# A change to a kernel

A Trainium2 kernel in raw Bass. Each change is traced through the code before it is run; then its result is given, and at the end why.

## The inputs

From the reference program:

~~~python
kernel_name = 'mk_hybrid_d2_jaxref_r8_d2ea3f'
~~~

The reference program's inputs, by name, type and shape:

~~~text
L0_attn_a_x: float32 [8, 256, 128]
L0_attn_a_W_dq: float32 [32, 128]
L0_attn_a_W_uq: float32 [128, 32]
L0_attn_a_W_dkv: float32 [32, 128]
L0_attn_a_W_uk: float32 [128, 32]
L0_attn_a_W_uv: float32 [128, 32]
L0_attn_a_W_o: float32 [128, 128]
L0_attn_b_Wq: float32 [128, 128]
L0_attn_b_bq: float32 [128]
L0_attn_b_Wk: float32 [128, 128]
L0_attn_b_bk: float32 [128]
L0_attn_b_Wv: float32 [128, 128]
L0_attn_b_bv: float32 [128]
L0_attn_b_Wf: float32 [16, 128]
L0_attn_b_bf: float32 [16]
L0_attn_b_Wo: float32 [128, 128]
L0_attn_b_bo: float32 [128]
L0_ffn_w_gate: float32 [352, 128]
L0_ffn_w_up: float32 [352, 128]
L0_ffn_w_down: float32 [128, 352]
L1_attn_a_lmlg: float32 [128]
L1_attn_a_theta: float32 [128]
L1_attn_a_last_conv_init: float32 [128]
L1_attn_b_w_qkv: float32 [128, 3072]
L1_attn_b_w_gate: float32 [128, 1024]
L1_attn_b_w_out: float32 [1024, 128]
L1_ffn_wqkv: float32 [2, 128, 1536]
L1_ffn_q_scale: float32 [2, 64]
L1_ffn_k_scale: float32 [2, 64]
L1_ffn_wo: float32 [2, 512, 128]
L1_ffn_ln_g: float32 [2, 128]
L1_ffn_ln_b: float32 [2, 128]
L1_ffn_w1: float32 [2, 128, 682]
L1_ffn_b1: float32 [2, 682]
L1_ffn_w2: float32 [2, 341, 128]
L1_ffn_b2: float32 [2, 128]
~~~

## The kernel

This version passes the check below. Parts that the changes do not touch are left out, as marked.

~~~python
from contextlib import ExitStack
import numpy as np
import concourse.bass as bass
from concourse import mybir
F32 = mybir.dt.float32
BF16 = mybir.dt.bfloat16
U32 = mybir.dt.uint32
ALU = mybir.AluOpType
ACT = mybir.ActivationFunctionType
AX = mybir.AxisListType
P = 128
NB = 8
NT = 2
T = NT * P
C = 128
# ... lines 16 to 22 left out
AH, AHD, KVL, QL = 16, 8, 32, 32
# ... lines 24 to 28 left out
FH, FHD = 8, 64
F_UNITS = 6
HID = 341
FCH = 114
FROWS = [FCH, FCH, HID - 2 * FCH]
# ... lines 34 to 40 stand in the diff
                 (f"ln_g{_l}", 1), (f"ln_b{_l}", 1), (f"b1_{_l}", 6), (f"b2_{_l}", C)]
G_LAYOUT = [("wqkvG", 3 * LH * LHD), ("wgG", LH * LHD), ("woG", 8 * C)]
def pack_views(tensor, layout):
    views, at = {}, 0
# ... lines 45 to 56 left out
COUNTS = {
# ... lines 58 to 64 left out
    "ffn4": {
        "dve_chain": 14, "quant_chain": 9, "var_ready": 1, "rstd_ready": 1, "xh_ready": 1,
        "xq_ready": 1, "xT_psum": 1, "xT_ready": 1, "gu_ready": NT, "silu_ready": NT, "h_ready": NT,
        "hq_ready": 1, "hqT_psum": NT, "hqT_ready": NT, "down_ready": 1, "down_used": 1,
    },
    "forget": {
        "dve_chain": 21, "var_ready": 1, "rstd_ready": 1, "xh_ready": 1,
        "stage_ready": 1, "xT_psum": 1, "xT_ready": 1, "c_proj": NT, "c_act": NT, "c_y": 1,
        "yT_psum": 1, "yT_ready": 1, "down_ready": 1, "down_used": 1,
# ... lines 74 to 80 stand in the diff
        "yT_psum": NT, "yT_ready": NT, "down_ready": 1, "down_used": 1, "shift_done": 32,
    },
    "mlp": {
        "dve_chain": 9, "hvar_ready": 1, "hrstd_ready": 1, "hn_ready": 1, "xT_psum": 1, "xT_ready": 1,
        "ag_ready": NCH, "gelu_ready": NCH, "f_ready": NCH, "down_ready": 1, "down_used": 1,
    },
    "lin": {
        "dve_chain": 5 + 2 * GROUPS, "var_ready": 1, "rstd_ready": 1, "xh_ready": 1,
        "stage_ready": 1, "xT_psum": 1, "xT_ready": 1, "p_ready": 16, "p_used": 16, "phi_done": 8,
        "lin_s": LH, "lin_st": LH, "lin_av": GROUPS, "lin_y": GROUPS,
        "yT_psum": 4, "yT_ready": 4, "down_ready": 1, "down_used": 1,
    },
}
COUNTS["mlp_last"] = dict(COUNTS["mlp"], dve_chain=15, var_ready=1, rstd_ready=1, xh_ready=1)
# ... lines 95 to 101 stand in the diff
CREDITS = {"xT_ready": 1, "misc_used": 1, "exp_ready": 4, "pt_ready": 2, "pt_copied": 2,
           "pv_done": 2, "o_used": 1, "h_ready": 2, "down_used": 1, "hqT_psum": 1,
           "shift_done": 16, "f_ready": 3, "p_used": 4, "phi_done": 2, "lin_st": 2, "lin_av": 2, "lin_y": 2}
NAMES = sorted({n for c in COUNTS.values() for n in c})
class Val:
    def __init__(self, sems, plan, at_stage):
        self.sems, self.counts = sems, COUNTS[plan[at_stage]]
        self.base = {n: CREDITS.get(n, 0) + NB * sum(COUNTS[k].get(n, 0) for k in plan[:at_stage])
                     for n in NAMES}
    def at(self, name, i, k):
        assert self.base[name] + k > 0 or (isinstance(i, int) and i * self.counts[name] + self.base[name] + k > 0), (name, k)
        return i * self.counts.get(name, 0) + self.base[name] + k
    def before(self, name):
        return self.base[name]
class Chain:
    def __init__(self, eng, val, name, i):
        self.eng, self.val, self.name, self.i, self.n = eng, val, name, i, 0
    def mark(self, ins):
        self.n += 1
        ins.then_inc(self.val.sems[self.name], 1)
        return self.n
    def wait(self, n):
        self.eng.wait_ge(self.val.sems[self.name], self.val.at(self.name, self.i, n))
    def link(self, ins):
        self.wait(self.mark(ins))
    def close(self):
        want = self.val.counts.get(self.name, 0)
        assert self.n == want, (self.name, self.n, want)
def build(nc, x, out, consts, w, plan):
    with ExitStack() as ctx:
        def sb(name, shape, dt=F32):
            return ctx.enter_context(nc.sbuf_tensor(name, shape, dt))
        sems = {n: ctx.enter_context(nc.semaphore(n)) for n in NAMES}
# ... lines 135 to 138 left out
        bank = [ctx.enter_context(nc.psum_tensor(f"bank{n}", [P, 512], F32)) for n in range(8)]
# ... lines 140 to 170 left out
        X = sb("X", [P, NB, NT, C])
# ... lines 172 to 182 left out
        ident = sb("ident", [P, P])
        identb = sb("identb", [P, P], BF16)
        masks = tmp["masks"]
        maskb = sb("maskb", [P, 2, 512], BF16)
# ... lines 187 to 195 left out
        nmax = sb("nmax", [P, A_UNITS, 4])
        prob = sb("prob", [P, 2, 512])
# ... lines 198 to 222 left out
        f_at = pack_views(packF, F_LAYOUT)
# ... lines 224 to 226 left out
        hT = sb("hT", [P, T])
        sq = tmp["sq"]; ssq = sb("ssq", [P, NT, 16, 1]); inv = sb("inv", [P, NT, 16, 1])
        t1 = tmp["t1"]; t2 = tmp["t2"]
        qk = sq
        qTF = tmp["qTF"]; vF = sb("vF", [P, NT, FH * FHD])
        denF = sb("denF", [P, NT, FH, 1]); rdenF = sb("rdenF", [P, NT, FH, 1])
        yF = tmp["yF"]; yTF = tmp["yTF"]
        nmaxF = sb("nmaxF", [P, F_UNITS, 4])
# ... lines 235 to 242 left out
        keysZ = tmp["keysG"]
# ... lines 244 to 262 left out
        layer = [sum(k == "win" for k in plan[:n + 1]) % 2 ^ 1 for n in range(len(plan))]
# ... lines 264 to 269 left out
        def _(sp):
            credit(sp, "shift_done")
            sp.dma_start(X[:], x).then_inc(x_loaded, 16)
            sp.wait_ge(setup_pool, 1)
            for dst, src in weight_loads:
                sp.dma_start(dst[:] if not isinstance(dst, bass.AP) else dst, src).then_inc(w_loaded, 16)
            for n, kind in enumerate(plan):
                if kind == "conv":
                    sp.wait_ge(sems["xh_ready"], vals[n - 2].at("xh_ready", NB - 1, 1))
# ... lines 279 to 282 left out
                with sp.Fori(0, NB) as i:
                    sp.wait_ge(sems["shift_done"], v.at("shift_done", i, 0))
                    sp.sem_inc(shift_started, 1)
                    sp.wait_ge(sems["down_used"], v.at("down_used", i, 1))
# ... lines 287 to 290 left out
            with sp.Fori(0, NB) as i:
                sp.wait_ge(sems["xh_ready"], v.at("xh_ready", i, 1))
                sp.sem_inc(shift_started, 1)
                sp.dma_start(out[:, bass.ds(i, 1)], X[:, bass.ds(i, 1)]).then_inc(out_stored, 16)
            sp.wait_ge(out_stored, 16 * NB)
        @block.gpsimd
        def _(pool):
# ... lines 298 to 305 left out
            pool.memset(hT[:], 0.0).then_inc(setup_pool, 1)
# ... lines 307 to 309 left out
            for n, kind in enumerate(plan):
                v = vals[n]
                if kind == "conv":
                    pool.wait_ge(setup_dve, N_SETUP)
                    pool.wait_ge(setup_act, 4)
                    pool.memset(keysZ[:], 0.0).then_inc(setup_pool, 1)
                if "lin" in plan[n + 1:n + 2]:
                    pool.wait_ge(sems["down_used"], v.before("down_used"))
                    pool.memset(keysZ[:, 4:8], 0.0).then_inc(setup_pool, 1)
# ... lines 319 to 321 left out
                def stage_copy(i):
                    ready = ANNOUNCES.get(plan[n - 1], "xh_ready")
                    pool.wait_ge(sems[ready], vals[n - 1].at(ready, i, 1))
                    pool.wait_ge(sems["xT_ready"], v.at("xT_ready", i, 0))
# ... lines 326 to 335 stand in the diff
                    if kind == "win":
                        rope_pool(i)
# ... lines 338 to 340 left out
                    if kind not in ("win", "mlp"):
                        rstd_of_batch(i)
        @block.vector
        def _(dve):
            def settle():
                dve.memset(scratch[:], 0.0)
            def normalise(v, i, ch):
# ... lines 348 to 354 left out
                dve.tensor_scalar(var[:], mv[:, :, 1], EPS, None, ALU.add).then_inc(sems["var_ready"], 1)
                dve.wait_ge(sems["rstd_ready"], v.at("rstd_ready", i, 1))
# ... lines 357 to 365 stand in the diff
                dve.wait_ge(sems["pv_done"], v.at("pv_done", i, u - 1))
                dve.tensor_copy(probT[:, u % 2], bank[4 + u % 2][:]).then_inc(sems["pt_copied"], 1)
            def attn_a(v, i):
                ch = Chain(dve, v, "dve_chain", i)
# ... lines 370 to 376 stand in the diff
                o = bank[7][:, 0:NT * AH * 9].rearrange("p (t h d) -> p t h d", t=NT, d=9)
                ch.link(dve.reciprocal(rden[:], o[:, :, :, 8:9]))
                y = yA[:].rearrange("p t (h d) -> p t h d", d=8)
                ch.mark(dve.tensor_tensor(y[:, 0], o[:, 0, :, 0:8], rden[:, 0].broadcast_to([P, AH, 8]), ALU.mult))
                dve.tensor_tensor(y[:, 1], o[:, 1, :, 0:8], rden[:, 1].broadcast_to([P, AH, 8]), ALU.mult).then_inc(sems["o_used"], 1)
                dve.wait_ge(sems["o_used"], v.at("o_used", i, 1))
                ch.link(dve.tensor_tensor(X[:, i], X[:, i], yA[:], ALU.add))
# ... lines 384 to 406 left out
            def residual(v, i, ch, src):
                dve.wait_ge(sems["down_ready"], v.at("down_ready", i, 1))
                dve.tensor_tensor(X[:, i].rearrange("p t c -> p (t c)"), X[:, i].rearrange("p t c -> p (t c)"),
                                  src, ALU.add).then_inc(sems["down_used"], 1)
                dve.wait_ge(sems["down_used"], v.at("down_used", i, 1))
                normalise(v, i, ch)
            def ffn4_x(v, i, vin):
                ch = Chain(dve, v, "quant_chain", i)
                dve.wait_ge(sems["xh_ready"], vin.at("xh_ready", i, 1))
                dve.wait_ge(sems["xT_ready"], v.at("xT_ready", i, 0))
                quantise([xq[:].rearrange("p (n k) -> p n k", k=FBL)], XH[:, i].rearrange("p t c -> p (t c)"),
                         NT * C // FBL, ch.link).then_inc(sems["xq_ready"], 1)
                ch.close()
            def ffn4_h(v, i, ch):
                for t in range(NT):
                    dve.wait_ge(sems["silu_ready"], v.at("silu_ready", i, t + 1))
                    dve.tensor_tensor(h[:, t], silu[:, t], bank[2 * t + 1][:, 0:FI], ALU.mult).then_inc(sems["h_ready"], 1)
                dve.wait_ge(sems["h_ready"], v.at("h_ready", i, NT))
                dve.wait_ge(sems["hqT_psum"], v.at("hqT_psum", i, 0))
                quantise([hq[:, t, 0:FI].rearrange("p (n k) -> p n k", k=FBL) for t in range(NT)],
                         h[:].rearrange("p t f -> p (t f)"), NT * FI // FBL, ch.link).then_inc(sems["hq_ready"], 1)
            def forget_step(v, s):
# ... lines 429 to 453 left out
                dve.tensor_tensor(yC[:].rearrange("p t (h d) -> p (t h) d", d=8), cnum[:].rearrange("p (c d) -> p c d", d=8),
                                  cden[:].rearrange("p (c o) -> p c o", o=1).broadcast_to([P, hd, 8]), ALU.mult).then_inc(sems["c_y"], 1)
                residual(v, s, ch, bank[3][:, 0:T])
                ch.close()
            def conv_step(v, i, vin):
# ... lines 459 to 461 left out
                ch.mark(dve.tensor_tensor(m2[:], cim[:], s_im[:], ALU.mult))
                ch.mark(dve.tensor_tensor(m3[:], cre[:], s_im[:], ALU.mult))
                ch.link(dve.tensor_tensor(m4[:], cim[:], s_re[:], ALU.mult))
                ch.mark(dve.tensor_tensor(m1[:], m1[:], m2[:], ALU.subtract))
                ch.link(dve.tensor_tensor(s_im[:], m3[:], m4[:], ALU.add))
                ch.link(dve.tensor_tensor(s_re[:], m1[:], XH[:, i], ALU.add))
                ch.link(dve.tensor_tensor(m2[:], s_re[:], XH[:, i], ALU.mult))
# ... lines 469 to 514 stand in the diff
                dve.wait_ge(sems["shift_done"], vin.at("shift_done", i, 32))
                dve.wait_ge(sems["down_used"], vin.at("down_used", i, 1))
                settle()
# ... lines 518 to 525 left out
                dve.tensor_scalar(hvar[:], mv[:, :, 1], EPS, None, ALU.add).then_inc(sems["hvar_ready"], 1)
                dve.wait_ge(sems["hrstd_ready"], v.at("hrstd_ready", i, 1))
                dve.wait_ge(sems["xT_ready"], v.at("xT_ready", i, 0))
# ... lines 529 to 534 left out
                for c in range(NCH):
                    n = FROWS[c]
                    dve.wait_ge(sems["gelu_ready"], v.at("gelu_ready", i, c + 1))
                    dve.scalar_tensor_tensor(ff[0:n, c], bank[c][0:n, 0:T], b1s[0:n, l, c:c + 1], gl[0:n, c], ALU.add,
                                             ALU.mult).then_inc(sems["f_ready"], 1)
                dve.wait_ge(sems["down_ready"], v.at("down_ready", i, 1))
                dve.tensor_tensor(XH[:, i].rearrange("p t c -> p (t c)"), XH[:, i].rearrange("p t c -> p (t c)"),
                                  bank[3][:, 0:T], ALU.add).then_inc(sems["down_used"], 1)
                if last:
                    dve.wait_ge(sems["down_used"], v.at("down_used", i, 1))
# ... lines 545 to 547 left out
            def lin(v, i):
# ... lines 549 to 560 left out
                for s in range(LH + 4):
                    if s < LH:
                        dve.wait_ge(sems["lin_s"], v.at("lin_s", i, s + 1))
                        dve.wait_ge(sems["lin_av"], v.at("lin_av", i, s // 2 - 1))
                        dve.tensor_tensor(ST[:, s % 4], bank[4 + s % 2][:, 0:3 * P], maskG[:], ALU.mult).then_inc(sems["lin_st"], 1)
                    if s >= 4 and s % 2 == 0:
# ... lines 567 to 573 left out
                        for c in range(4):
                            hh, t = 2 * g + c // 2, c % 2
                            cols = slice(LHD * hh, LHD * hh + LHD)
# ... lines 577 to 582 left out
            dve.tensor_copy(identb[:], ident[:]).then_inc(setup_dve, 1)
            dve.tensor_copy(maskb[:], masks[:]).then_inc(setup_dve, 1)
# ... lines 585 to 589 left out
            dve.tensor_tensor(kblk[:], keff[:].rearrange("p (o l) -> p o l", o=1).broadcast_to([P, AH, KVL]),
                              blk[:].rearrange("p (h o) -> p h o", o=1).broadcast_to([P, AH, KVL]), ALU.mult).then_inc(setup_dve, 1)
            dve.wait_ge(setup_pe, 3)
            dve.tensor_scalar(qproj[:], bank[2][:], float(AHD) ** -0.5, None, ALU.mult).then_inc(setup_dve, 1)
# ... lines 594 to 633 left out
            for n, kind in enumerate(plan):
                v = vals[n]
                if kind == "ffn4":
                    vin = vals[n - 1]
                    vin = vals[n - 1]
                    def ffn4_batch(i, last):
# ... lines 640 to 644 left out
                        ch.close()
                    ffn4_x(v, 0, vin)
                    with dve.Fori(0, NB - 1) as i:
                        ffn4_batch(i, False)
# ... lines 649 to 656 stand in the diff
                        mlp(v, i, layer[n], vals[n - 1], kind == "mlp_last")
                    continue
                if kind == "lin":
                    dve.wait_ge(setup_pool, 13)
                    with dve.Fori(0, NB) as i:
# ... lines 662 to 677 left out
        def _(act):
            credit(act, "xT_ready", "misc_used", "exp_ready")
            def take(v, i, k, dst, src):
                act.wait_ge(sems["misc_ready"], v.at("misc_ready", i, k))
                act.activation(dst, src, ACT.Copy).then_inc(sems["misc_used"], 1)
            def take_xT(v, i, src):
                act.wait_ge(sems["xT_psum"], v.at("xT_psum", i, 1))
                act.activation(xT[:], src[:, 0:T], ACT.Copy).then_inc(sems["xT_ready"], 1)
            def attn_a(v, i):
                take_xT(v, i, bank[6])
                act.wait_ge(sems["misc_ready"], v.at("misc_ready", i, 1))
                for j in range(4):
                    rows_ = slice(KVL * j, KVL * j + KVL)
# ... lines 691 to 695 left out
                for u in range(A_UNITS):
                    _, heads, keys = attn_unit(u, 4)
# ... lines 698 to 702 left out
                    ins.then_inc(sems["exp_ready"], 1)
            def ffn4(v, i):
# ... lines 705 to 708 left out
                for t in range(NT):
                    act.wait_ge(sems["hqT_psum"], v.at("hqT_psum", i, t + 1))
                    act.activation(hqT[:, t].rearrange("p n c -> p (n c)"), bank[5 + t][:, 0:NCH * P],
                                   ACT.Copy).then_inc(sems["hqT_ready"], 1)
            def forget_act(v, s):
                take_xT(v, s, bank[6])
                for t in range(NT):
# ... lines 716 to 718 left out
                    act.activation(cE[:, t], bank[t][:, 0:2 * C], ACT.Exp)
                    act.activation(cR[:, t], bank[t][:, 0:2 * C], ACT.Relu)
                    act.activation(cV[:, s, t], bank[t][:, 2 * C:3 * C], ACT.Copy)
# ... lines 722 to 756 stand in the diff
                    n = FROWS[c]
                    act.wait_ge(sems["ag_ready"], v.at("ag_ready", i, c + 1))
                    act.activation(gl[0:n, c], bank[c][0:n, T:2 * T], ACT.Gelu, bias=b1s[0:n, l, 3 + c:4 + c]).then_inc(sems["gelu_ready"], 1)
            def lin(v, i):
# ... lines 761 to 775 left out
                for b in range(4):
                    act.wait_ge(sems["yT_psum"], v.at("yT_psum", i, b + 1))
                    act.activation(yTG[:, b // 2, 4 * (b % 2):4 * (b % 2) + 4], bank[b][:].rearrange("p (c k) -> p c k", k=P),
                                   ACT.Copy).then_inc(sems["yT_ready"], 1)
# ... lines 780 to 782 left out
            act.activation(lg[:], lg[:], ACT.Exp).then_inc(setup_act, 1)
            act.wait_ge(setup_act, 1)
            act.activation(gam[:], lg[:], ACT.Exp, scale=-1.0).then_inc(setup_act, 1)
# ... lines 786 to 788 left out
            for n, kind in enumerate(plan):
                v = vals[n]
                if kind == "attn_a":
                    with act.Fori(0, NB) as i:
                        attn_a(v, i)
                if kind == "ffn4":
                    with act.Fori(0, NB) as i:
                        ffn4(v, i)
                if kind == "forget":
                    for s in range(NB):
# ... lines 799 to 806 stand in the diff
                if kind == "lin":
                    with act.Fori(0, NB) as i:
                        lin(v, i)
        @block.tensor
        def _(pe):
# ... lines 812 to 822 left out
            for m in range(3):
                for n in range(NCH):
                    ins = pe.transpose(bank[5 + m][:, n * P:(n + 1) * P], wquant[:, (NCH * m + n) * P:(NCH * m + n + 1) * P], ident[:])
                ins.then_inc(setup_pe, 1)
            for l in range(2):
                for c in range(6):
                    lo, n = HID * (c // 3) + FCH * (c % 3), FROWS[c % 3]
                    ins = pe.matmul(bank[1][0:n, 6 * l + c:6 * l + c + 1], f_at[f"w1_{l}"][:, lo:lo + n], f_at[f"ln_b{l}"],
                                    start=True, stop=True)
# ... lines 832 to 848 stand in the diff
                        pe.wait_ge(sems["pt_copied"], v.at("pt_copied", i, u - 1))
                        for n in range(4):
                            ins = pe.transpose(bank[4 + u % 2][:, n * P:(n + 1) * P], prob[:, u % 2, n * P:(n + 1) * P], ident[:])
                        ins.then_inc(sems["pt_ready"], 1)
                    if s >= 3:
                        u = s - 3
                        t, heads, keys = attn_unit(u, groups)
                        pe.wait_ge(sems["pt_copied"], v.at("pt_copied", i, u + 1))
                        for n in range(4):
                            h, kt = heads[n * P // keys], n % (keys // P)
                            o, val, first = values(h, t, kt, u, n)
# ... lines 860 to 895 stand in the diff
                pe.wait_ge(sems["hn_ready"], v.at("hn_ready", i, 1))
                pe.transpose(bank[4][:, 0:P], hn[:, 0], ident[:])
                pe.transpose(bank[4][:, P:T], hn[:, 1], ident[:]).then_inc(sems["xT_psum"], 1)
                pe.wait_ge(sems["xT_ready"], v.at("xT_ready", i, 1))
                for c in range(NCH):
                    n = FROWS[c]
                    pe.wait_ge(sems["f_ready"], v.at("f_ready", i, c - 2))
                    for m in range(2):
                        lo = HID * m + FCH * c
                        ins = pe.matmul(bank[c][0:n, m * T:(m + 1) * T], w1s[:, l, lo:lo + n], xT[:], start=True, stop=True)
                    ins.then_inc(sems["ag_ready"], 1)
                pe.wait_ge(sems["down_used"], v.at("down_used", i, 0))
# ... lines 908 to 915 left out
            def lin(v, i):
                transpose_stage(v, i, bank[6])
                wg, wq_ = g_at["wgG"], g_at["wqkvG"]
                for n in range(16):
                    pe.wait_ge(sems["p_used"], v.at("p_used", i, n - 3))
                    if n < 8:
                        for m in range(2):
                            lo = 1024 * (n // 4) + P * (2 * (n % 4) + m)
# ... lines 924 to 931 left out
                pe.wait_ge(sems["down_used"], v.at("down_used", i, 0))
# ... lines 933 to 958 left out
                for t in range(NT):
                    pe.wait_ge(sems["yT_ready"], v.at("yT_ready", i, 2 * t + 2))
# ... lines 961 to 964 left out
            def ffn4(v, i):
                pe.wait_ge(sems["xq_ready"], v.at("xq_ready", i, 1))
                pe.transpose(bank[4][:, 0:P], xq[:, 0:P], ident[:])
                pe.transpose(bank[4][:, P:T], xq[:, P:T], ident[:]).then_inc(sems["xT_psum"], 1)
                pe.wait_ge(sems["xT_ready"], v.at("xT_ready", i, 1))
# ... lines 970 to 979 left out
                pe.wait_ge(sems["down_used"], v.at("down_used", i, 0))
# ... lines 981 to 986 left out
            def forget_pe(v, s):
# ... lines 988 to 994 left out
                for t in range(NT):
                    ins = pe.transpose(bank[2][:, t * P:(t + 1) * P], yC[:, t], ident[:])
                ins.then_inc(sems["yT_psum"], 1)
                pe.wait_ge(sems["yT_ready"], v.at("yT_ready", s, 1))
                pe.wait_ge(sems["down_used"], v.at("down_used", s, 0))
                for t in range(NT):
                    pe.matmul(bank[3][:, t * P:(t + 1) * P], ones1[:], bo[:], start=True, stop=False)
                    ins = pe.matmul(bank[3][:, t * P:(t + 1) * P], yT[:, t * P:(t + 1) * P], woTb[:], start=False, stop=True)
# ... lines 1003 to 1012 stand in the diff
                transpose_stage(v, i, bank[6])
                pe.wait_ge(sems["o_used"], v.at("o_used", i, 0))
                pe.matmul(bank[7][:, 0:T], wdkvT4[:].rearrange("p j l -> p (j l)"), xT[:], start=True, stop=True).then_inc(sems["misc_ready"], 1)
# ... lines 1016 to 1024 left out
                taken(v, i, 6)
                def scores(h, t, keys):
                    return qT[:, h // 4, t * P:(t + 1) * P], ckvZ[:, h % 4, 0:keys]
# ... lines 1028 to 1034 stand in the diff
                    pe.wait_ge(sems[name], v.before(name))
                if kind == "attn_a":
                    with pe.Fori(0, NB) as i:
                        attn_a(v, i)
                if kind == "ffn4":
                    with pe.Fori(0, NB) as i:
                        ffn4(v, i)
                if kind == "forget":
# ... lines 1043 to 1050 stand in the diff
                if kind == "lin":
                    pe.wait_ge(g_loaded, 16)
                    with pe.Fori(0, NB) as i:
                        lin(v, i)
def tile_tokens(a):
    return np.ascontiguousarray(a.reshape(NB, NT, P, C).transpose(2, 0, 1, 3))
def pack(layout, parts):
    out = np.zeros((P, sum(n for _, n in layout)), np.float32)
    at = 0
# ... lines 1060 to 1072 left out
def constants():
# ... lines 1074 to 1094 left out
    rope = np.stack([8.0 * cos * scale, 8.0 * sin * scale, cos / scale, sin / scale], 1)
    rope = rope.reshape(NT, P, 4, FHD).transpose(1, 0, 2, 3)
    more = {"masks_f": mf, "mask_g": mg, "rope": rope}
# ... lines 1098 to 1140 left out
~~~

## The check

Each version is built for the chip and then run in the instruction-level simulator with its race detector on. The run must end, and the outputs must be finite and agree with the reference within bounds. A version can fail by a data race, a semaphore race, a deadlock, NaN or inf, wrong values, a read of memory that it has not written, or a refusal by the build. The simulator fills memory that was never written with NaN and refuses most reads of bytes that still belong to an earlier tile. The race detector takes semaphore waits and drains, with what follows from them, as order. Queue order serves between TensorE's matmuls and transposes, except in the row-tile case below; on another engine it does not order a compute instruction's write after an earlier compute instruction's read, whatever the distance. It also counts as data races, when nothing orders them, two engines on one PSUM bank and 32-partition quadrant, reads included; two matmuls from different row tiles of one tiling mode into one bank and quadrant; and two Pool instructions in which different Q7 cores both read or both write the same 16 partitions, the cores being counted from each operand's start partition. A wait on an engine's compute instruction covers its earlier compute instructions. Most reads of SBUF or PSUM bytes last written under another tensor's name are refused, padding included.

## Change 1, to the kernel above

~~~diff
--- before.py
+++ after.py
@@ -34,7 +34,7 @@
 LH, LHD = 16, 64
 GROUPS = LH // 2
 A_UNITS = 12
-WBANKS = [(0, 1, 2), (3, 6, 7)]
+F_SCORE_BANKS, F_QK_BANKS = 2, (2, 3)
 F_LAYOUT = []
 for _l in range(2):
     F_LAYOUT += [(f"wqkv{_l}", 3 * FH * FHD), (f"wo{_l}", 4 * C), (f"w1_{_l}", 2 * HID), (f"w2_{_l}", 3 * C),
@@ -74,7 +74,8 @@
     },
     "conv": {"dve_chain": 14, "var_ready": 1, "rstd_ready": 1, "xh_ready": 1},
     "win": {
-        "dve_chain": 3, "stage_ready": 1, "xT_psum": 1, "xT_ready": 1, "qkv_ready": NT, "sq_ready": NT,
+        "dve_chain": 1, "ssq_chain": NT, "stage_ready": 1, "xT_psum": 1, "xT_ready": 1, "qk_psum": NT, "sq_ready": NT,
+        "v_psum": NT, "v_ready": NT,
         "ssq_ready": NT, "inv_ready": NT, "rope_ready": NT, "rope_sum": NT, "qk_ready": NT,
         "qkT_psum": NT, "qkT_ready": NT, "s_ready": F_UNITS, "max_ready": F_UNITS, "exp_ready": F_UNITS,
         "pt_ready": F_UNITS, "pt_copied": F_UNITS, "pv_done": F_UNITS, "y_ready": NT,
@@ -95,7 +96,7 @@
 PSUM_READ = {"norm0": [], "attn_a": ["exp_ready", "pt_copied", "misc_used", "o_used"],
              "ffn4": ["xT_ready", "hqT_ready", "h_ready", "down_used"],
              "forget": ["xT_ready", "c_act", "yT_ready", "down_used"], "conv": [],
-             "win": ["exp_ready", "pt_copied", "y_ready", "yT_ready", "down_used"],
+             "win": ["exp_ready", "pt_copied", "y_ready", "yT_ready", "v_ready", "down_used"],
              "mlp": ["xT_ready", "f_ready", "down_used"], "mlp_last": ["xT_ready", "f_ready", "down_used"],
              "lin": ["lin_st", "lin_y", "yT_ready", "down_used"]}
 ANNOUNCES = {"mlp": "down_used", "win": "down_used"}
@@ -326,10 +327,10 @@
                     pool.tensor_copy(xst[:], XH[:, i]).then_inc(sems["stage_ready"], 1)
                 def rope_pool(i):
                     for t in range(NT):
+                        pool.wait_ge(sems["rope_ready"], v.at("rope_ready", i, t + 1))
+                        pool.tensor_tensor(t1[:, t], t1[:, t], t2[:, t], ALU.add).then_inc(sems["rope_sum"], 1)
                         pool.wait_ge(sems["ssq_ready"], v.at("ssq_ready", i, t + 1))
                         pool.tensor_tensor(inv[:, t, :, 0], ssq[:, t, :, 0], mhalf[:, 0:16], ALU.pow).then_inc(sems["inv_ready"], 1)
-                        pool.wait_ge(sems["rope_ready"], v.at("rope_ready", i, t + 1))
-                        pool.tensor_tensor(t1[:, t], t1[:, t], t2[:, t], ALU.add).then_inc(sems["rope_sum"], 1)
                 with pool.Fori(0, NB) as i:
                     if kind in STAGED:
                         stage_copy(i)
@@ -357,9 +358,9 @@
                 ch.mark(dve.tensor_scalar(XH[:, i, 0], X[:, i, 0], mv[:, 0, 0:1], rstd[:, 0:1], ALU.subtract, ALU.mult))
                 dve.tensor_scalar(XH[:, i, 1], X[:, i, 1], mv[:, 1, 0:1], rstd[:, 1:2], ALU.subtract,
                                   ALU.mult).then_inc(sems["xh_ready"], 1)
-            def attn_max(v, i, u, heads, keys, out_):
+            def attn_max(v, i, u, heads, keys, out_, banks):
                 dve.wait_ge(sems["s_ready"], v.at("s_ready", i, u + 1))
-                dve.tensor_reduce(out_[:, u, 0:heads], bank[u % 4][:].rearrange("p (h k) -> p h k", k=keys),
+                dve.tensor_reduce(out_[:, u, 0:heads], bank[u % banks][:].rearrange("p (h k) -> p h k", k=keys),
                                   AX.X, ALU.max, negate=True).then_inc(sems["max_ready"], 1)
             def attn_copy(v, i, u):
                 dve.wait_ge(sems["pt_ready"], v.at("pt_ready", i, u + 1))
@@ -370,7 +371,7 @@
                 for s in range(A_UNITS + 2):
                     if s < A_UNITS:
                         _, heads, keys = attn_unit(s, 4)
-                        attn_max(v, i, s, len(heads), keys, nmax)
+                        attn_max(v, i, s, len(heads), keys, nmax, 4)
                     if s >= 2:
                         attn_copy(v, i, s - 2)
                 dve.wait_ge(sems["pv_done"], v.at("pv_done", i, A_UNITS))
@@ -469,46 +470,67 @@
                 ch.link(dve.tensor_tensor(X[:, i], X[:, i], m2[:], ALU.add))
                 normalise(v, i, ch)
                 ch.close()
-            def rope_half(bk, kind_, l, t, lo):
-                a = bk[:].rearrange("p (h d) -> p h d", d=FHD)
-                o = t2[:, t, lo:lo + 512].rearrange("p (h d) -> p h d", d=FHD)
+            def rope_part(v, i, l, t, m):
+                if m == 0:
+                    dve.wait_ge(sems["sq_ready"], v.at("sq_ready", i, t + 1))
+                def heads(a):
+                    return a.rearrange("p (h d) -> p h d", d=FHD)
+                a, cols = heads(bank[F_QK_BANKS[m]][:]), slice(512 * m, 512 * m + 512)
+                dve.tensor_tensor(heads(t1[:, t, cols]), a, rope[:, l, t, 2 * m:2 * m + 1].broadcast_to([P, FH, FHD]), ALU.mult)
                 for half in range(2):
                     d, e = slice(32 * half, 32 * half + 32), slice(32 - 32 * half, 64 - 32 * half)
-                    tab = rope[:, l, t, kind_:kind_ + 1, d].broadcast_to([P, FH, 32])
-                    ins = dve.tensor_tensor(o[:, :, d], a[:, :, e], tab, ALU.mult)
-                return ins
-            def win(v, i, l):
+                    tab = rope[:, l, t, 2 * m + 1:2 * m + 2, d].broadcast_to([P, FH, 32])
+                    ins = dve.tensor_tensor(heads(t2[:, t, cols])[:, :, d], a[:, :, e], tab, ALU.mult)
+                if m == 1:
+                    ins.then_inc(sems["rope_ready"], 1)
+            def norms(v, i, t, ch):
+                ch.link(dve.tensor_reduce(ssq[:, t], sq[:, t].rearrange("p (h d) -> p h d", d=FHD), AX.X, ALU.add))
+                dve.tensor_scalar(ssq[:, t], ssq[:, t], 1e-24, None, ALU.max).then_inc(sems["ssq_ready"], 1)
+            def scaled(v, i, t):
+                dve.wait_ge(sems["inv_ready"], v.at("inv_ready", i, t + 1))
+                dve.wait_ge(sems["rope_sum"], v.at("rope_sum", i, t + 1))
+                dve.tensor_tensor(qk[:, t].rearrange("p (h d) -> p h d", d=FHD), t1[:, t].rearrange("p (h d) -> p h d", d=FHD),
+                                  inv[:, t].broadcast_to([P, 16, FHD]), ALU.mult).then_inc(sems["qk_ready"], 1)
+            def win_first(v, l):
+                sch = Chain(dve, v, "ssq_chain", 0)
+                for t in range(NT):
+                    rope_part(v, 0, l, t, 0)
+                    rope_part(v, 0, l, t, 1)
+                    norms(v, 0, t, sch)
+                for t in range(NT):
+                    scaled(v, 0, t)
+                sch.close()
+            def win(v, i, l, more):
                 ch = Chain(dve, v, "dve_chain", i)
-                for t in range(NT):
-                    bq, bk = bank[WBANKS[t][0]], bank[WBANKS[t][1]]
-                    dve.wait_ge(sems["sq_ready"], v.at("sq_ready", i, t + 1))
-                    ch.link(dve.tensor_reduce(ssq[:, t], sq[:, t].rearrange("p (h d) -> p h d", d=FHD), AX.X, ALU.add))
-                    dve.tensor_scalar(ssq[:, t], ssq[:, t], 1e-24, None, ALU.max).then_inc(sems["ssq_ready"], 1)
-                    for m, bk_ in enumerate((bq, bk)):
-                        dve.tensor_tensor(t1[:, t, 512 * m:512 * m + 512].rearrange("p (h d) -> p h d", d=FHD),
-                                          bk_[:].rearrange("p (h d) -> p h d", d=FHD),
-                                          rope[:, l, t, 2 * m:2 * m + 1].broadcast_to([P, FH, FHD]), ALU.mult)
-                    rope_half(bq, 1, l, t, 0)
-                    rope_half(bk, 3, l, t, 512).then_inc(sems["rope_ready"], 1)
-                for t in range(NT):
-                    dve.wait_ge(sems["inv_ready"], v.at("inv_ready", i, t + 1))
-                    dve.wait_ge(sems["rope_sum"], v.at("rope_sum", i, t + 1))
-                    dve.tensor_tensor(qk[:, t].rearrange("p (h d) -> p h d", d=FHD), t1[:, t].rearrange("p (h d) -> p h d", d=FHD),
-                                      inv[:, t].broadcast_to([P, 16, FHD]), ALU.mult).then_inc(sems["qk_ready"], 1)
+                n = i + 1
+                sch = Chain(dve, v, "ssq_chain", n)
                 for s in range(F_UNITS + 2):
                     if s < F_UNITS:
                         _, heads, keys = attn_unit(s, 2)
-                        attn_max(v, i, s, len(heads), keys, nmaxF)
+                        attn_max(v, i, s, len(heads), keys, nmaxF, F_SCORE_BANKS)
                     if s >= 2:
                         attn_copy(v, i, s - 2)
+                    if more:
+                        if s in (1, 4):
+                            rope_part(v, n, l, s // 4, 0)
+                        if s in (2, 5):
+                            rope_part(v, n, l, s // 4, 1)
+                        if s in (3, 6):
+                            norms(v, n, s // 6, sch)
+                        if s == 6:
+                            scaled(v, n, 0)
+                if more:
+                    sch.close()
                 dve.wait_ge(sems["pv_done"], v.at("pv_done", i, F_UNITS))
                 ch.link(dve.reciprocal(rdenF[:], denF[:]))
                 for t in range(NT):
                     dve.tensor_tensor(yF[:, t].rearrange("p (h d) -> p h d", d=FHD), bank[6 + t][:].rearrange("p (h d) -> p h d", d=FHD),
                                       rdenF[:, t].broadcast_to([P, FH, FHD]), ALU.mult).then_inc(sems["y_ready"], 1)
+                if more:
+                    scaled(v, n, 1)
                 dve.wait_ge(sems["down_ready"], v.at("down_ready", i, 1))
                 dve.tensor_tensor(XH[:, i].rearrange("p t c -> p (t c)"), XH[:, i].rearrange("p t c -> p (t c)"),
-                                  bank[0][:, 0:T], ALU.add).then_inc(sems["down_used"], 1)
+                                  bank[6][:, 0:T], ALU.add).then_inc(sems["down_used"], 1)
                 ch.close()
             def mlp(v, i, l, vin, last):
                 ch = Chain(dve, v, "dve_chain", i)
@@ -649,8 +671,10 @@
                     ffn4_batch(NB - 1, True)
                     continue
                 if kind == "win":
-                    with dve.Fori(0, NB) as i:
-                        win(v, i, layer[n])
+                    win_first(v, layer[n])
+                    with dve.Fori(0, NB - 1) as i:
+                        win(v, i, layer[n], True)
+                    win(v, NB - 1, layer[n], False)
                     continue
                 if kind.startswith("mlp"):
                     with dve.Fori(0, NB) as i:
@@ -722,35 +746,57 @@
                     act.activation(cEf[:, t], bank[t][:, 3 * C:CQ], ACT.Exp, scale=-1.0).then_inc(sems["c_act"], 1)
                 act.wait_ge(sems["yT_psum"], v.at("yT_psum", s, 1))
                 act.activation(yT[:], bank[2][:, 0:T], ACT.Copy).then_inc(sems["yT_ready"], 1)
-            def win(v, i):
+            def shifted(v, i):
                 act.wait_ge(sems["xT_psum"], v.at("xT_psum", i, 1))
-                act.activation(hT[0:64, :], bank[4][0:64, 0:T], ACT.Copy)
-                act.activation(hT[64:128, 1:T], bank[4][64:128, 0:T - 1], ACT.Copy).then_inc(sems["xT_ready"], 1)
-                for t in range(NT):
-                    bq, bk, bv = (bank[n] for n in WBANKS[t])
-                    act.wait_ge(sems["qkv_ready"], v.at("qkv_ready", i, t + 1))
-                    act.activation(sq[:, t, 0:512], bq[:], ACT.Square)
-                    act.activation(sq[:, t, 512:1024], bk[:], ACT.Square)
-                    act.activation(vF[:, t], bv[:], ACT.Copy).then_inc(sems["sq_ready"], 1)
-                for t in range(NT):
-                    act.wait_ge(sems["qkT_psum"], v.at("qkT_psum", i, t + 1))
-                    act.activation(qTF[:, :, t * P:(t + 1) * P], bank[4][:].rearrange("p (h c) -> p h c", c=P), ACT.Copy)
-                    for j in range(2):
-                        rows_ = slice(64 * j, 64 * j + 64)
-                        ins = act.activation(keysZ[rows_, 0:4, j, t * P:(t + 1) * P],
-                                             bank[5][rows_].rearrange("p (h c) -> p h c", c=P), ACT.Copy)
-                    ins.then_inc(sems["qkT_ready"], 1)
+                act.activation(hT[0:64, :], bank[2][0:64, 0:T], ACT.Copy)
+                act.activation(hT[64:128, 1:T], bank[2][64:128, 0:T - 1], ACT.Copy).then_inc(sems["xT_ready"], 1)
+            def squares(v, i, t):
+                act.wait_ge(sems["qk_psum"], v.at("qk_psum", i, t + 1))
+                for m in range(2):
+                    ins = act.activation(sq[:, t, 512 * m:512 * m + 512], bank[F_QK_BANKS[m]][:], ACT.Square)
+                ins.then_inc(sems["sq_ready"], 1)
+            def take_qkT(v, i, t):
+                act.wait_ge(sems["qkT_psum"], v.at("qkT_psum", i, t + 1))
+                act.activation(qTF[:, :, t * P:(t + 1) * P], bank[2 * t][:].rearrange("p (h c) -> p h c", c=P), ACT.Copy)
+                for j in range(2):
+                    rows_ = slice(64 * j, 64 * j + 64)
+                    ins = act.activation(keysZ[rows_, 0:4, j, t * P:(t + 1) * P],
+                                         bank[2 * t + 1][rows_].rearrange("p (h c) -> p h c", c=P), ACT.Copy)
+                ins.then_inc(sems["qkT_ready"], 1)
+            def take_values(v, i):
+                for t in range(NT):
+                    act.wait_ge(sems["v_psum"], v.at("v_psum", i, t + 1))
+                    act.activation(vF[:, t], bank[4 + t][:], ACT.Copy).then_inc(sems["v_ready"], 1)
+            def win_first(v):
+                shifted(v, 0)
+                for t in range(NT):
+                    squares(v, 0, t)
+                take_qkT(v, 0, 0)
+                take_values(v, 0)
+                take_qkT(v, 0, 1)
+            def win(v, i, more):
+                n = i + 1
+                if more:
+                    shifted(v, n)
                 for u in range(F_UNITS):
                     t, heads, keys = attn_unit(u, 2)
                     act.wait_ge(sems["max_ready"], v.at("max_ready", i, u + 1))
                     act.wait_ge(sems["pt_ready"], v.at("pt_ready", i, u - 1))
-                    for n, hh in enumerate(heads):
-                        ins = act.activation(prob[:, u % 2, n * keys:(n + 1) * keys], bank[u % 4][:, n * keys:(n + 1) * keys],
-                                             ACT.Exp, bias=nmaxF[:, u, n:n + 1], accum_out=denF[:, t, hh])
+                    for m, hh in enumerate(heads):
+                        ins = act.activation(prob[:, u % 2, m * keys:(m + 1) * keys],
+                                             bank[u % F_SCORE_BANKS][:, m * keys:(m + 1) * keys],
+                                             ACT.Exp, bias=nmaxF[:, u, m:m + 1], accum_out=denF[:, t, hh])
                     ins.then_inc(sems["exp_ready"], 1)
+                    if more and u in (0, 3):
+                        squares(v, n, u // 3)
+                if more:
+                    take_qkT(v, n, 0)
+                    take_values(v, n)
                 for t in range(NT):
                     act.wait_ge(sems["yT_psum"], v.at("yT_psum", i, t + 1))
-                    act.activation(yTF[:, t].rearrange("p c k -> p (c k)"), bank[4 + t][:], ACT.Copy).then_inc(sems["yT_ready"], 1)
+                    act.activation(yTF[:, t].rearrange("p c k -> p (c k)"), bank[6 + t][:], ACT.Copy).then_inc(sems["yT_ready"], 1)
+                if more:
+                    take_qkT(v, n, 1)
             def mlp(v, i, l):
                 take_xT(v, i, bank[4])
                 for c in range(NCH):
@@ -799,8 +845,10 @@
                         forget_act(v, s)
                 if kind == "win":
                     act.wait_ge(setup_pool, 12)
-                    with act.Fori(0, NB) as i:
-                        win(v, i)
+                    win_first(v)
+                    with act.Fori(0, NB - 1) as i:
+                        win(v, i, True)
+                    win(v, NB - 1, False)
                 if kind.startswith("mlp"):
                     with act.Fori(0, NB) as i:
                         mlp(v, i, layer[n])
@@ -832,17 +880,19 @@
             ins.then_inc(setup_pe, 1)
             pe.wait_ge(setup_dve, N_SETUP)
             credit(pe, "pt_ready", "pv_done", "hqT_psum", "lin_av")
-            def attention(v, i, units, groups, mask, scores, values):
+            def attention(v, i, units, groups, banks, mask, scores, values, between=None):
                 for s in range(units + 3):
                     if s < units:
                         t, heads, keys = attn_unit(s, groups)
-                        pe.wait_ge(sems["exp_ready"], v.at("exp_ready", i, s - 3))
-                        pe.matmul(bank[s % 4][:], identb[:], mask[:, t], start=True, stop=True)
+                        pe.wait_ge(sems["exp_ready"], v.at("exp_ready", i, s + 1 - banks))
+                        pe.matmul(bank[s % banks][:], identb[:], mask[:, t], start=True, stop=True)
                         for n, h in enumerate(heads):
                             q, k = scores(h, t, keys)
-                            ins = pe.matmul(bank[s % 4][:, n * keys:(n + 1) * keys], q, k, start=False, stop=True,
+                            ins = pe.matmul(bank[s % banks][:, n * keys:(n + 1) * keys], q, k, start=False, stop=True,
                                             skip_group_check=True)
                         ins.then_inc(sems["s_ready"], 1)
+                    if between:
+                        between(s)
                     if 2 <= s < units + 2:
                         u = s - 2
                         pe.wait_ge(sems["exp_ready"], v.at("exp_ready", i, u + 1))
@@ -860,36 +910,62 @@
                             ins = pe.matmul(o, probT[:, u % 2, n * P:(n + 1) * P], val, start=first,
                                             stop=(kt == keys // P - 1), skip_group_check=True)
                         ins.then_inc(sems["pv_done"], 1)
-            def win(v, i, l):
-                transpose_stage(v, i, bank[4])
-                pe.wait_ge(sems["down_used"], v.at("down_used", i, 0))
-                for t in range(NT):
-                    for m in range(3):
-                        ins = pe.matmul(bank[WBANKS[t][m]][:], hT[:, t * P:(t + 1) * P], f_at[f"wqkv{l}"][:, 512 * m:512 * m + 512],
-                                        start=True, stop=True)
-                    ins.then_inc(sems["qkv_ready"], 1)
-                for t in range(NT):
-                    pe.wait_ge(sems["qk_ready"], v.at("qk_ready", i, t + 1))
-                    if t:
-                        pe.wait_ge(sems["qkT_ready"], v.at("qkT_ready", i, t))
-                    for c in range(8):
-                        ins = pe.transpose(bank[4 + c // 4][:, (c % 4) * P:(c % 4 + 1) * P], qk[:, t, c * P:(c + 1) * P], ident[:])
-                    ins.then_inc(sems["qkT_psum"], 1)
+            def project_qk(v, i, l, t):
+                if t == 0:
+                    pe.wait_ge(sems["xT_ready"], v.at("xT_ready", i, 1))
+                else:
+                    pe.wait_ge(sems["rope_ready"], v.at("rope_ready", i, 1))
+                    pe.wait_ge(sems["sq_ready"], v.at("sq_ready", i, 1))
+                for m in range(2):
+                    ins = pe.matmul(bank[F_QK_BANKS[m]][:], hT[:, t * P:(t + 1) * P], f_at[f"wqkv{l}"][:, 512 * m:512 * m + 512],
+                                    start=True, stop=True)
+                ins.then_inc(sems["qk_psum"], 1)
+            def transpose_qk(v, i, t):
+                pe.wait_ge(sems["qk_ready"], v.at("qk_ready", i, t + 1))
+                for c in range(8):
+                    ins = pe.transpose(bank[2 * t + c // 4][:, (c % 4) * P:(c % 4 + 1) * P], qk[:, t, c * P:(c + 1) * P], ident[:])
+                ins.then_inc(sems["qkT_psum"], 1)
+            def project_values(l):
+                for t in range(NT):
+                    pe.matmul(bank[4 + t][:], hT[:, t * P:(t + 1) * P], f_at[f"wqkv{l}"][:, 1024:1536],
+                              start=True, stop=True).then_inc(sems["v_psum"], 1)
+            def win_first(v, l):
+                transpose_x(v, 0, bank[2])
+                for t in range(NT):
+                    project_qk(v, 0, l, t)
+                transpose_qk(v, 0, 0)
+                project_values(l)
+                transpose_qk(v, 0, 1)
+            def win(v, i, l, more):
+                n = i + 1
                 pe.wait_ge(sems["qkT_ready"], v.at("qkT_ready", i, NT))
+                pe.wait_ge(sems["v_ready"], v.at("v_ready", i, NT))
                 def scores(h, t, keys):
                     return qTF[:, h // 2, t * P:(t + 1) * P], keysZ[:, h // 2, h % 2, 0:keys]
                 def values(h, t, kt, u, n):
                     return bank[6 + t][:, h * FHD:(h + 1) * FHD], vF[:, kt, h * FHD:(h + 1) * FHD], u in (0, 2) and n == 0
-                attention(v, i, F_UNITS, 2, maskFb, scores, values)
+                def between(s):
+                    if more and s == 0:
+                        transpose_x(v, n, bank[2])
+                    if more and s in (1, 4):
+                        project_qk(v, n, l, s // 4)
+                    if s == 3:
+                        pe.wait_ge(sems["down_used"], v.at("down_used", i, 0))
+                attention(v, i, F_UNITS, 2, F_SCORE_BANKS, maskFb, scores, values, between)
+                if more:
+                    transpose_qk(v, n, 0)
+                    project_values(l)
                 for t in range(NT):
                     pe.wait_ge(sems["y_ready"], v.at("y_ready", i, t + 1))
                     for c in range(4):
-                        ins = pe.transpose(bank[4 + t][:, c * P:(c + 1) * P], yF[:, t, c * P:(c + 1) * P], ident[:])
+                        ins = pe.transpose(bank[6 + t][:, c * P:(c + 1) * P], yF[:, t, c * P:(c + 1) * P], ident[:])
                     ins.then_inc(sems["yT_psum"], 1)
-                for t in range(NT):
-                    pe.wait_ge(sems["yT_ready"], v.at("yT_ready", i, t + 1))
+                if more:
+                    transpose_qk(v, n, 1)
+                pe.wait_ge(sems["yT_ready"], v.at("yT_ready", i, NT))
+                for t in range(NT):
                     for c in range(4):
-                        ins = pe.matmul(bank[0][:, t * P:(t + 1) * P], yTF[:, t, c], f_at[f"wo{l}"][:, c * C:(c + 1) * C],
+                        ins = pe.matmul(bank[6][:, t * P:(t + 1) * P], yTF[:, t, c], f_at[f"wo{l}"][:, c * C:(c + 1) * C],
                                         start=(c == 0), stop=(c == 3))
                 ins.then_inc(sems["down_ready"], 1)
             def mlp(v, i, l):
@@ -1003,10 +1079,12 @@
                 ins.then_inc(sems["down_ready"], 1)
             def taken(v, i, k):
                 pe.wait_ge(sems["misc_used"], v.at("misc_used", i, k))
-            def transpose_stage(v, i, dst):
+            def transpose_x(v, i, dst):
                 pe.wait_ge(sems["stage_ready"], v.at("stage_ready", i, 1))
                 pe.transpose(dst[:, 0:P], xst[:, 0], ident[:])
                 pe.transpose(dst[:, P:T], xst[:, 1], ident[:]).then_inc(sems["xT_psum"], 1)
+            def transpose_stage(v, i, dst):
+                transpose_x(v, i, dst)
                 pe.wait_ge(sems["xT_ready"], v.at("xT_ready", i, 1))
             def attn_a(v, i):
                 taken(v, i, 0)
@@ -1028,7 +1106,7 @@
                 def values(h, t, kt, u, n):
                     o = (t * AH + h) * 9
                     return bank[7][:, o:o + 9], vaug[:, kt, h], u == 0 and n == 0
-                attention(v, i, A_UNITS, 4, maskb, scores, values)
+                attention(v, i, A_UNITS, 4, 4, maskb, scores, values)
             for n, kind in enumerate(plan):
                 v = vals[n]
                 for name in PSUM_READ[plan[n - 1]] if n else ():
@@ -1043,8 +1121,10 @@
                     for s in range(NB):
                         forget_pe(v, s)
                 if kind == "win":
-                    with pe.Fori(0, NB) as i:
-                        win(v, i, layer[n])
+                    win_first(v, layer[n])
+                    with pe.Fori(0, NB - 1) as i:
+                        win(v, i, layer[n], True)
+                    win(v, NB - 1, layer[n], False)
                 if kind.startswith("mlp"):
                     with pe.Fori(0, NB) as i:
                         mlp(v, i, layer[n])
~~~

### Trace

1. Hunks in order.
- `WBANKS` gives way to score banks 0–1 and qk banks 2–3.
- `COUNTS["win"]`: `dve_chain` 1; new `ssq_chain`, `qk_psum`, `v_psum`, `v_ready` (2 each); `qkv_ready` removed.
- `PSUM_READ["win"]` gains `v_ready`.
- Pool: the `t1 + t2` add now precedes the `pow`.
- `attn_max` takes `banks`; `attn_a` passes 4.
- DVE `win` is split; batch n = i+1 is prepared inside batch i; the residual reads bank 6.
- DVE driver: `win_first`, `Fori(0, 7)`, last batch.
- ACT `win`: xT from bank 2, qkT from banks 2t and 2t+1, values from 4+t, yT from 6+t; same driver.
- PE `attention` takes `banks` and `between`; PE `win` is split; `transpose_x` is separated; same driver.

2. Counts. `ch` links only the reciprocal, giving 1. `sch` links one reduce per `norms`: s=3 gives t=0, s=6 gives t=1, total 2 = NT; `win_first` also 2. `s // 4` maps s=1,2 to t=0 and s=4,5 to t=1. `win_first` supplies batch 0 and trips 0..6 supply batches 1..7, so every count is met 8 times. The lowest wait, `exp_ready` at k = 0+1−2 = −1, has credit 4; the assert holds. For `attn_a`, s+1−4 = s−3 as before. Each semaphore keeps one incrementing engine.

3. Can the queues form a cycle in a middle trip (i=3, n=4)?
- Pool finished `rope_pool(3)` during batch 2, and `stage_copy(4)` needs `xT_ready` (4,0), raised by `shifted(3)` in batch 2.
- PE s=0: `transpose_x(4)`; ACT `shifted(4)`; PE s=1: `project_qk(4,0)`; ACT exp u=0, then `squares(4,0)`; DVE s=1,2 ropes and raises `rope_ready` (4,1). Its `attn_copy(0)` needs the PE transposes of s=2, which need only exp u=0.
- PE s=4: `project_qk(4,1)` needs `rope_ready` (4,1), already raised. ACT exp u=3 needs `pt_ready` (3,2) from PE s=3, then `squares(4,1)` releases DVE s=4.
- Pool: add t0, `pow` t0 (after DVE s=3), add t1 (after s=5), `pow` t1 (after s=6). `scaled(4,0)` at s=6 has both inputs.
- Tail: PE `transpose_qk(4,0)`, values, y transposes, `transpose_qk(4,1)` (needs `scaled(4,1)`, issued right after the y multiplies), then the `yT_ready` wait. ACT takes them in that same order. DVE waits on `down_ready` last.
Every wait points backwards. In `win_first`, DVE's second rope needs `project_qk(0,1)`, which needs only the first rope. The last trip drops all `more` work.

4. Banks 2 and 3. Is `transpose_x(n)` at s=0 ordered after `take_qkT(i,1)`? `pe.wait_ge(sems["qkT_ready"], v.at("qkT_ready", i, NT))` opens `win`. `project_qk` t=0 waits on `xT_ready` (n,1), the end of `shifted`. The Trainium skill, "PSUM — Partial Sum Buffer", states that two engines on one bank and quadrant collide, reads included. `rope_part` m=0 waits on `sq_ready`, raised after both Squares, so ACT and DVE never share the bank. `project_qk` t=1 waits on `rope_ready` (n,1), attached to the last DVE read, which covers the earlier ones. `transpose_qk(n,1)` waits on `qk_ready` (n,2), a DVE instruction later than the t=1 ropes.

5. Banks 0 and 1. Scores s wait on `exp_ready` s−1, the exp of unit s−2 on the same bank, which itself followed `max_ready`. The max of unit s follows `s_ready`. `transpose_qk(n,0)` comes after s=7, where PE waited on `exp_ready` (i,6). The next batch's scores follow the `qkT_ready` wait.

6. Banks 4 and 5. `project_values` follows s=8, which waited on `pt_copied` (i,6), the last DVE copy. The next probability transposes come after `pe.wait_ge(sems["v_ready"], v.at("v_ready", i, NT))`.

7. Banks 6 and 7. The y transposes into 6+t wait on `y_ready` t+1, the DVE read of that bank. The down matmuls into bank 6 wait on `yT_ready` (i,2). Does the next PV write at s=3 meet the residual read? `between(3)` runs before the `s >= 3` block and waits on `down_used` (i,0). Bank 7's ACT read is covered by the earlier `yT_ready` wait. The down groups for t=0 and t=1 run one after the other, each opened with `start=(c == 0)`; the second start clears bits of a finished group and keeps its data. PV still opens with `start` at u=0 and u=2, so leftover bits are cleared.

8. Removed wait: `down_used` (i,0) ahead of the projections. For batch 0 after `mlp`, `PSUM_READ` holds `down_used`. After `conv` that list is empty, but `transpose_x` waits on `stage_ready`, which followed conv's `xh_ready` on DVE. That covers ffn4's earlier DVE read of bank 3, and through DVE's `silu_ready` wait ACT's read of bank 2.

9. SBUF buffers, with `qk = sq`.
- `sq[:, t]`: `squares(n,t)` waits on `qk_psum`, a PE instruction later than `transpose_qk(i,t)`. `scaled` overwrites it after the linked reduce.
- `t1`, `t2`: a DVE write after DVE's read in `scaled(i,t)` needs a real wait. The path `qk_ready` → `transpose_qk` → `qk_psum` → `sq_ready` → the m=0 wait supplies it; `rope_sum` covers Pool's accesses.
- `ssq`, `inv`: the reduce follows the `inv_ready` wait of the earlier `scaled`; `pow` follows `ssq_ready`, later on DVE than that `scaled`.
- `qTF`, `keysZ`, `vF`: ACT writes wait on `qkT_psum` and `v_psum`, raised after all score and PV matmuls of batch i.
- `hT`: still holds batch n at `project_values`; `shifted(n+1)` waits on the later `xT_psum`. Column 0 of rows 64–127 keeps its memset zero.
- `denF`, `nmaxF`, `rdenF`: `max_ready` of the next batch is later on DVE than the reciprocal; `s_ready` follows `qkT_ready`; `pv_done` follows PE's `y_ready` wait.
- `yF`, `yTF`: closed by `down_ready` and `yT_psum`.

10. Placement. `t1`, `t2`, `sq` for batch n are now live beside `qTF`, `yF`, `yTF`, `keysZ` of batch i. The lines that build `tmp` are left out, as are the bodies of SP's shift DMAs. No tensor is added, the net new semaphores are three, and every new operand keeps the engine and memory kind of the one it replaces: Pool touches SBUF only, and each DVE instruction has at most one PSUM input.

11. Weighing. The printed lines show matching counts, no wait cycle, and an ordering for each reused bank and buffer. The riskiest new access is the PV matmul into bank 6 against the previous batch's residual read, closed by `pe.wait_ge(sems["down_used"], v.at("down_used", i, 0))` at s=3. The remaining doubt lies in the unprinted `tmp` layout. The version is expected to pass.

Verdict before the run: it passes the check (chance of passing: 80 in 100).

### Result

The version passed the check.

## Why change 1 passed

A near version failed with a data race:

~~~text
PsumBankConflict: PSUM bank conflict (core 0): Activation READ(bank2) and the earlier DVE READ(bank2) both use PSUM bank 2, partitions 0-31, and nothing orders them: the earlier instruction is DVE instruction #1303 and engine Activation is only synchronized with DVE instructions through #1298.
Prior Instruction I-1763 : DVE TensorTensor out=[dt.float32@arena_ffn4_set+2080:[[4480, 128], [64, 8], [1, 32]]] in=[dt.float32@bank2_set:[[512, 128], [64, 8], [1, 32]], dt.float32@rope_set+96:[[1024, 128], [0, 8], [1, 32]]] op=AluOpType.mult 
[cut]
~~~

From that version to this one:

~~~diff
--- before.py
+++ after.py
@@ -473,5 +473,5 @@
             def rope_part(v, i, l, t, m):
                 if m == 0:
-                    dve.wait_ge(sems["qk_psum"], v.at("qk_psum", i, t + 1))
+                    dve.wait_ge(sems["sq_ready"], v.at("sq_ready", i, t + 1))
                 def heads(a):
                     return a.rearrange("p (h d) -> p h d", d=FHD)
@@ -485,5 +485,4 @@
                     ins.then_inc(sems["rope_ready"], 1)
             def norms(v, i, t, ch):
-                dve.wait_ge(sems["sq_ready"], v.at("sq_ready", i, t + 1))
                 ch.link(dve.tensor_reduce(ssq[:, t], sq[:, t].rearrange("p (h d) -> p h d", d=FHD), AX.X, ALU.add))
                 dve.tensor_scalar(ssq[:, t], ssq[:, t], 1e-24, None, ALU.max).then_inc(sems["ssq_ready"], 1)
@@ -789,6 +788,6 @@
                                              ACT.Exp, bias=nmaxF[:, u, m:m + 1], accum_out=denF[:, t, hh])
                     ins.then_inc(sems["exp_ready"], 1)
-                    if more and u in (0, 4):
-                        squares(v, n, u // 4)
+                    if more and u in (0, 3):
+                        squares(v, n, u // 3)
                 if more:
                     take_qkT(v, n, 0)
~~~

In the changed `win`, banks 2 and 3 (`F_QK_BANKS`) have two readers per projection: ACT in `squares` and DVE in `rope_part`. The Trainium skill, "PSUM — Partial Sum Buffer", states that two engines on one bank and quadrant collide, reads against reads included. The message applies the same rule.

The line that separates the readers is `dve.wait_ge(sems["sq_ready"], v.at("sq_ready", i, t + 1))` at m == 0. `sq_ready` is raised on the last Square, which covers the first, so both ACT reads are complete before DVE reads either bank. The next tile's Squares follow `qk_psum`, which PE raises after waiting on `rope_ready`.

The near version waited on `qk_psum` there. `squares` waits on that same count, so one PE increment released both engines with nothing between them. The message names the DVE side, I-1763: a multiply of `bank2_set` with `rope_set`, 8 heads of 32 columns, a half-rotation of `rope_part` with m = 0. The ACT read of bank 2 is not printed; by elimination it is the Square with m = 0, since `shifted` in `win_first` ends before the projection that the rope reads wait for, and the later `shifted` and `take_qkT` read bank 2 only after PE instructions that follow a `qk_ready` wait. In that version the `sq_ready` wait sat in `norms`, which comes after that tile's rope reads and ordered the reduce, not those reads. The moved wait still precedes that reduce. The pass is a simulator result; a chip was not run.

The trace in hindsight. Step 4 decided it: "`rope_part` m=0 waits on `sq_ready`, raised after both Squares" is the line whose absence failed the near version. Step 11 ranked the PV write into bank 6 as the riskiest access; the near run points to banks 2 and 3 instead. Step 10 rested on left-out lines, the `tmp` layout and SP's shift DMAs; steps 7 and 8 rested partly on unprinted lines (`attn_unit`, conv's DVE driver, the `plan` that the `PSUM_READ` loop indexes). The pass settles, for the simulator, that batch n's `t1`, `t2` and `sq` do not clash with batch i's `qTF`, `yF`, `yTF` and `keysZ`.

To carry over. When a change gives one PSUM bank and quadrant two reading engines, check that semaphore waits or drains, with what follows from them, order one reader after the other's completion. A wait by both on the producer's semaphore orders neither against the other.
